# Second pass walks the w1 column groups backwards and reuses the turning-point group; w1 block sums move from GpSimd to the Vector engine

A Trainium2 kernel in raw Bass, reviewed for correctness before it was run.

## The reference

~~~python
import numpy as np
import jax
import jax.numpy as jnp
def _softmax(x, axis=-1):
    return jax.nn.softmax(x, axis=axis)
def _gelu(x):
    return jax.nn.gelu(x, approximate=True)
def _silu(x):
    return jax.nn.silu(x)
def _sigmoid(x):
    return jax.nn.sigmoid(x)
def _layernorm(x, axis=-1, eps=1e-05):
    m = jnp.mean(x, axis=axis, keepdims=True)
    v = jnp.var(x, axis=axis, keepdims=True)
    return (x - m) / jnp.sqrt(v + eps)
def _scatter_add(tgt, idx, src, axis=0):
    return tgt.at[idx].add(src)
def _segment_sum(src, seg, n):
    return jax.ops.segment_sum(src, seg, n)
kernel_name = 'mk_adaln_ffn_d1_seqx_r4_7f282e'
def setup_inputs(seed: int=0):
    np.random.seed(seed)
    _w = jnp.asarray
    def _rec_inputs():
        import jax
        import jax.numpy as jnp
        _rk = jax.random.key(seed)
        x = -7.109e-05 + 0.9999 * jax.random.normal(jax.random.fold_in(_rk, 1), (32, 64, 1024), jnp.float32)
        _lenS = 64 - jax.random.randint(jax.random.fold_in(_rk, 7), (32,), 0, max(1, 64 // 4) + 1, jnp.int32)
        _lenS2 = 64 - jax.random.randint(jax.random.fold_in(_rk, 8), (32,), 0, max(1, 64 // 4) + 1, jnp.int32)
        itok_B_0_15 = jax.random.randint(jax.random.fold_in(_rk, 11), (32,), 0, 16, jnp.int32)
        return (x, itok_B_0_15)
    x, itok_B_0_15 = _rec_inputs()
    def _L0_cond_setup():
        import jax, jax.numpy as jnp
        import numpy as np
        B, C, T = (64, 64, 1024)
        S, D = (16, 64)
        key = jax.random.key(seed)
        k1, k2, k3 = jax.random.split(key, 3)
        x = jax.random.normal(k1, (B, C, T), dtype=jnp.float32)
        condition = jax.random.randint(k2, (B,), 0, S, dtype=jnp.int64)
        bound = float(np.sqrt(6.0 / C))
        weights = jax.random.uniform(k3, (S, C, D), dtype=jnp.float32, minval=-bound, maxval=bound)
        return {'x': x, 'condition': condition, 'weights': weights}
    _L0_cond_all = _L0_cond_setup()
    _L0_cond_in = {k: v for k, v in _L0_cond_all.items() if k in ('weights',)}
    del _L0_cond_all
    def _L0_ffn_setup():
        import jax, jax.numpy as jnp
        import numpy as np
        B, S, D, F = (4, 512, 1024, 4096)
        key = jax.random.key(seed)
        k = jax.random.split(key, 5)
        scale_in = 1.0 / np.sqrt(D)
        scale_out = 1.0 / np.sqrt(F)
        return {'input': jax.random.normal(k[0], (B, S, D), dtype=jnp.float32), 'inter_w': jax.random.normal(k[1], (D, F), dtype=jnp.float32) * scale_in, 'inter_b': jax.random.normal(k[2], (F,), dtype=jnp.float32) * 0.02, 'output_w': jax.random.normal(k[3], (F, D), dtype=jnp.float32) * scale_out, 'output_b': jax.random.normal(k[4], (D,), dtype=jnp.float32) * 0.02}
    _L0_ffn_all = _L0_ffn_setup()
    _L0_ffn_in = {k: v for k, v in _L0_ffn_all.items() if k in ('inter_w', 'inter_b', 'output_w', 'output_b')}
    del _L0_ffn_all
    return {'x': x, 'itok_B_0_15': itok_B_0_15, 'L0_cond_weights': _L0_cond_in['weights'], 'L0_ffn_inter_w': _L0_ffn_in['inter_w'], 'L0_ffn_inter_b': _L0_ffn_in['inter_b'], 'L0_ffn_output_w': _L0_ffn_in['output_w'], 'L0_ffn_output_b': _L0_ffn_in['output_b']}
def reference(x, itok_B_0_15, L0_cond_weights, L0_ffn_inter_w, L0_ffn_inter_b, L0_ffn_output_w, L0_ffn_output_b):
    import jax
    import jax.numpy as jnp
    def _L0_cond_ref(x, condition, weights):
        import jax, jax.numpy as jnp
        import numpy as np
        B, C, T = (64, 64, 1024)
        S, D = (16, 64)
        W = weights[condition]
        return jnp.einsum('bct,bcd->bdt', x, W)
    def _L0_ffn_ref(input, inter_w, inter_b, output_w, output_b):
        import jax, jax.numpy as jnp
        import numpy as np
        B, S, D, F = (4, 512, 1024, 4096)
        h = jax.nn.gelu(jnp.einsum('bsd,df->bsf', input, inter_w) + inter_b, approximate=True)
        out = jnp.einsum('bsf,fd->bsd', h, output_w) + output_b
        return out
    x = x + _L0_ffn_ref(_L0_cond_ref(x, itok_B_0_15, L0_cond_weights), L0_ffn_inter_w, L0_ffn_inter_b, L0_ffn_output_w, L0_ffn_output_b)
    return x
_drawn_inputs = setup_inputs
def setup_inputs(seed=0):
    import zlib
    import numpy as np
    out = dict(_drawn_inputs(seed))
    spreads = {}
    factors = {'L0_ffn_inter_b': 5.585, 'L0_ffn_output_b': 3.976}
    for name, (base, spread) in spreads.items():
        noise = np.random.default_rng([zlib.crc32(name.encode()), seed]).standard_normal(out[name].shape)
        drawn = base * np.exp(spread * noise) if base else spread * noise
        out[name] = jnp.asarray(drawn.astype(out[name].dtype))
    for name, factor in factors.items():
        out[name] = (out[name] * factor).astype(out[name].dtype)
    return out
~~~

## The kernel before

This version passed the check below.

Parts that the change does not touch are left out, as marked.

~~~python
from contextlib import ExitStack
import concourse.bass as bass
from concourse import mybir
F32 = mybir.dt.float32
F32R = mybir.dt.float32r
I32 = mybir.dt.int32
ALU = mybir.AluOpType
ACT = mybir.ActivationFunctionType
P = 128
BANK = 512
KIB = 1024
BASE = 1152
PRODUCTS = 7
FRESH = (0, 1, 5)
ROLE = (0, 1, 0, 1, 0, 1, 0)
RANK = 26
TARGETS = ((("10", 1),), (("01", 1),), (("30", -1),), (("00", 1), ("30", 1)), (("00", -1),),
           (("31", 1),), (("30", 1), ("31", 1)), (("21", -1),), (("01", -1),), (("31", -1),),
           (("20", -1), ("30", -1), ("31", -1)), (("30", -1),), (("10", 1), ("31", 1)), (), (("00", -1),), (("20", -1),),
           (("00", 1), ("01", 1), ("10", -1), ("11", -1)), (("01", -1), ("11", 1)), (("10", 1), ("11", 1)), (("21", 1),),
           (("20", 1),), (("00", -1), ("30", -1)), (("11", -1), ("21", 1)), (("11", -1), ("21", 1)), (("10", -1),),
           (("21", -1),))
FRESH2 = (0, 1, 6, 7, 8, 10, 17, 18, 19, 20, 21, 25)
P_PART = (0, 1, 15, 16, 4, None, 3, None, 5, None, 6, 7, None, None, 8, 6, 9, 10, 11, 12, None, 2, 13, 12, 14, 13)
Q_PART = (None, None, None, None, None, 0, None, 1, None, 2, 3, 4, 3, 5, None, 6, None, 3, 7, 8, 7, None, 7, None, None, 9)
P_PARTS, Q_PARTS = 17, 10
SUM_0 = (15, 16, 4)
SUM_2 = (3,)
BUFFER = (0, 1, 0, 0, 3, 0, 2, 0, 1, 2, 0, 6, 5, 2, 1, 4, 3, 0, 2, 5, 0, 3, 0, 2, 1, 0)
MIX = {2: 0, 3: 1, 6: 2, 5: 3, 7: 4, 9: 5, 10: 6, 11: 7, 13: 8, 17: 9, 14: 10, 18: 11, 20: 12, 21: 13, 22: 14, 23: 15, 24: 16, 25: 17}
# ... lines 31 to 33 left out
def build(nc, x, itok, cond_w, w1, b1, w2, b2, out):
    B, C, D = x.shape
    SETS = cond_w.shape[0]
    F = w1.shape[1]
    PER = P // C
    PASSES = 2
    TILES = B // PER // PASSES
    KB = D // P
    KH = KB // 2
    GROUP = 512
    NG = F // GROUP
    GROUPS = PASSES * NG
    CHUNKS = 2 * PRODUCTS
    S1STEPS = GROUPS * CHUNKS
    KS = NG
    RING = 3
    WARM = 11
    HRING = 5
    PAIRS = RANK * KS // 2
    TB = 4
    NPART = 10
# ... lines 55 to 60 left out
    p_mem = nc.dram_tensor("p_mem", [P_PARTS, NG // 2, P, 2, BANK], F32, kind="Internal").ap()
    q_mem = nc.dram_tensor("q_mem", [Q_PARTS, NG // 2, P, 2, BANK], F32, kind="Internal").ap()
    y_raw_mem = nc.dram_tensor("y_raw_mem", [KH, P, 4, BANK], F32, kind="Internal").ap()
    y_mem = nc.dram_tensor("y_mem", [PRODUCTS, P, 2, KH, BANK], F32, kind="Internal").ap()
    with ExitStack() as ctx:
        def at(name, kib, shape, dt=F32):
            return nc.alloc_sbuf_tensor_at(name, [P, *shape], dt, offset=BASE + int(kib * KIB))
        def sem(name):
            return ctx.enter_context(nc.semaphore(name))
        w2_buf = [at(f"w2_buf{i}", k, [KS, BANK]) for i, k in enumerate((0, 16, 32, 48, 96, 128, 200))]
        OUT = {b: at(f"out{b}", k, [TB, BANK]) for b, k in
               (("10", 64), ("01", 72), ("30", 80), ("00", 88), ("31", 144), ("21", 152), ("20", 184), ("11", 192))}
        y = [at(f"y{i}", 16 * i, [2, KH, BANK], F32R) for i in range(PRODUCTS)]
        y_whole = {i: at(f"y_whole{i}", 16 * i + 8, [KH, BANK]) for i in (2, 3, 4, 5, 6)}
        b11 = t1_y = y_whole[2]
        b22 = y_whole[3]
        b12 = t3_y = y_whole[4]
        b21 = y_whole[5]
        t2_y = t4_y = y_whole[6]
        w1_raw = [at("w1_raw0", 112, [KB, GROUP]), at("w1_raw1", 128, [KB, GROUP])]
        c11, c12, c22, c21 = (at(n, 144 + 4 * i, [2, BANK]) for i, n in enumerate(("c11", "c12", "c22", "c21")))
        g11, g12, g22, g21 = (at(n, 184 + 4 * i, [2, BANK]) for i, n in enumerate(("g11", "g12", "g22", "g21")))
        x1 = [at(f"x1_{j}", k, [D]) for j, k in enumerate((128, 132, 136, 140, 156, 216, 200, 184))]
        lhs = [at(f"lhs{i}", 160 + 4 * i, [2, BANK], F32R) for i in range(RING)]
        rhs = [at(f"rhs{i}", 172 + 4 * i, [2, BANK], F32R) for i in range(RING)]
        s4_w, s1_w, s2_w = (at(n, 172 + 4 * i, [KH, 2 * P]) for i, n in enumerate(("s4_w", "s1_w", "s2_w")))
        x0 = at("x0", 172, [TILES, D])
        y1_stage = [at(f"y1_stage{i}", 188 + 4 * i, [KB, P]) for i in range(2)]
        h_raw = [at(f"h_raw{i}", k, [2, BANK]) for i, k in enumerate((112, 116, 120, 124, 216))]
        part = [at(f"part{i}", 200 + 2 * i, [BANK]) for i in range(NPART)]
        y1_in = at("y1_in", 184, [4, BANK])
        y1_out = [at(f"y1_out{i}", 192 + 4 * i, [2, BANK], F32R) for i in range(2)]
        cond_all = at("cond_all", 204, [SETS, C])[0:C]
        wdiag = at("wdiag", 208, [PASSES * TILES, P])
        b1_rows = at("b1_rows", 220, [P])
        b1_col = at("b1_col", 220.5, [F // P])
        itok_sb = at("itok_sb", 221, [B], I32)
        ones = at("ones", 96, [2 * P])
        table_ahead = at("table_ahead", 221.25, [8])
        ps = ctx.enter_context(nc.psum_tensor("ps", [P, 8, BANK], F32))
        itok_in = sem("itok_in")
# ... lines 102 to 155 left out
        def by_runs(columns):
            return columns.rearrange("p (b a) -> p a b", a=2)
        def runs(kept):
            return kept.rearrange("p (a b) -> p a b", a=2)
        def by_pairs(kept):
            return kept.rearrange("p (a b) -> p b a", a=2)
        def blk(b):
            return slice(b * P, (b + 1) * P)
        def step1(n, c):
            return n * CHUNKS + c
        def step2(t, q=0):
            return S1STEPS + t * KS + q
        def rhs_n(t, q=0):
            return t * KS + q
        def bank1(n, role, p):
            return 4 * (n % 2) + 2 * role + p
        def bank2(t, tb):
            return 4 * (t % 2) + tb
        def w1_part(n, c):
            i, p = divmod(c, 2)
            raw = w1_raw[n % 2]
            lo, hi = slice(p * P, (p + 1) * P), slice((2 + p) * P, (3 + p) * P)
            return (raw[:, 0:KH, lo], s1_w[:, :, lo], s2_w[:, :, lo], s4_w[:, :, lo],
                    raw[:, 0:KH, hi], raw[:, KH:KB, lo], raw[:, KH:KB, hi])[i]
        def split1(s, part):
            return lhs[s % RING][:, part, :].rearrange("p (k f) -> p k f", k=KH)
        def w2_part(t, q):
            return w2_buf[BUFFER[t]][:, q, :]
        def h_part(t, q):
            return h_raw[(t * KS + q) // 2 % HRING][:, q % 2, :]
        def summed(n):
            return P_PART[2 * n // KS] is not None and Q_PART[2 * n // KS] is not None
        def sums(n):
            return sum(summed(i) for i in range(n % HRING, n + 1, HRING))
        def blocks(n):
            return (c11, c12, c22, c21) if n < NG - 1 else (g11, g12, g22, g21)
        def kept(k, n):
            first, second = {4: (32, 16), 7: (16, 0), 8: (32, 0)}.get(k, (16, 16))
            return first * min(n, NG) + second * max(n - NG, 0)
        def wait_kept(engine, k, n):
            if n > NG and k == 8:
# ... lines 197 to 201 left out
        def y1_item(n, c):
            slot = 6 * (n - 1) + c // 2 - 1
            kb, i = divmod(slot, PRODUCTS + 2)
            return kb * PRODUCTS + i - 2 if 0 < n < NG - 1 and c in range(2, CHUNKS, 2) and i >= 2 else None
        ALL_ACT, ALL_DVE = 10, 6
        BEHIND = (1, 1, 3, 3, 5, 5, 7, 9)
        def which(engine, i):
            return engine.value_load(itok_sb[0:1, i:i + 1], min_val=0, max_val=SETS - 1)
        def pick(i, number):
            j, s = divmod(i, PER)
            rows = slice(s * C, (s + 1) * C)
            return wdiag[rows, j:j + 1, rows], cond_all[:, bass.ds(number, 1), :]
        def out_of(dram, b):
            i, n = int(b[0]), int(b[1])
            return dram[i // 2, :, TB * (i % 2):TB * (i % 2 + 1), n * BANK:(n + 1) * BANK]
        ENDS = (slice(0, BANK // 2), slice(BANK // 2, BANK))
        LAST = RANK - 1
        ADDED = adds(LAST - 1)
        @block.sync
        def _(sp):
            def load_w1(n):
                i, g = n % 2, n % NG
                if n >= 2:
                    sp.wait_ge(lhs_lo, step1(n - 2, CHUNKS))
                for k in range(2):
                    cols = slice(0, GROUP)
                    if n == 0 and k == 0:
                        sp.dma_start(w1_raw[0][:, 0:KH, 0:2 * P], w1_v[:, 0:KH, 0:2 * P]).then_inc(a11_in, 16)
                        cols = slice(2 * P, GROUP)
                    sp.dma_start(w1_raw[i][:, k * KH:(k + 1) * KH, cols],
                                 w1_v[:, k * KH:(k + 1) * KH, g * GROUP + cols.start:g * GROUP + cols.stop]).then_inc(w1_in[i][k], 16)
            def keep(mem, i, n, tile, done):
                g = n % NG
                sp.dma_start(mem[i, g // 2, :, g % 2, :], tile).then_inc(done, 16)
            def keep_part(mem, i, n, k):
                sp.wait_ge(part_made[k], n + 1)
                keep(mem, i, n, part[k][:], part_kept[k])
            def keep_first(n, c):
                h11, h12, h22, h21 = blocks(n)
                if c == 0:
                    sp.wait_ge(c12_gelu, 2 * n + 2)
                    keep(p_mem, 13, n, h12[:, 1, :], c12_kept)
                    sp.wait_ge(c22_gelu, 2 * n + 2)
                    keep(p_mem, 14, n, h22[:, 1, :], c22_kept)
                if c == 1:
# ... lines 247 to 292 left out
            def load_y(i):
                if i == 0:
                    for k in range(2):
                        sp.wait_ge(y1_kept[k], 16 * KH * PRODUCTS // 2)
                sp.wait_ge(step_done, step1(NG - 1, 2 * i + 2))
                sp.dma_start(y[i][:].bitcast(F32), y_mem[i]).then_inc(y_in[i], 16)
            def load_h(n):
                t, u = divmod(n, KS // 2)
                if n >= HRING:
                    sp.wait_ge(lhs_lo, step2(0, 2 * (n - HRING) + 2))
                mem, i = (p_mem, P_PART[t]) if P_PART[t] is not None else (q_mem, Q_PART[t])
                sp.dma_start(h_raw[n % HRING][:], mem[i, u]).then_inc(h_in[n % HRING], 16)
# ... lines 305 to 315 left out
            for j in range(2, TILES):
                sp.dma_start(x0[:, j, :], x_tok[0, :, j, :]).then_inc(x0_in[j], 16)
            load_w1(0)
            for j in range(TILES):
                if j == TILES - 2:
                    sp.wait_ge(cond_done, 2 * KB)
                sp.dma_start(x1[j][:], x_tok[1, :, j, :]).then_inc(x1_in[j], 16)
            for j in range(TILES):
                sp.wait_ge(y1_taken, 2 * (j + 1))
                n, cols = j // TB, blk(j % TB)
                for k in range(2):
                    sp.dma_start(y_raw_mem[:, :, 2 * k + n, cols].rearrange("k p t -> p k t"),
                                 y1_stage[j % 2][:, k * KH:(k + 1) * KH, :]).then_inc(y1_staged[j % 2], 16)
                if j == TB:
                    load_w1(1)
            for n in range(GROUPS):
                for c in range(CHUNKS):
                    if c == (4 if n == NG else 0) and 0 < n < GROUPS - 1:
                        load_w1(n + 1)
                    if 0 < n <= NG:
                        keep_first(n - 1, c)
                    elif n > NG:
                        keep_second(n - 1, c)
                    if (n, c) == (1, 2):
                        for i in range(2):
                            sp.wait_ge(y1_staged[i], 32 * TB)
                        sp.dma_start(y1_in[:], y_raw_mem[0]).then_inc(y1_back, 16)
                    if y1_item(n, c) is not None:
                        keep_y1(y1_item(n, c))
                    if n == NG - 1 and c in range(4, CHUNKS, 2):
                        load_y(c // 2 - 2)
                    if n == NG and c in (0, 2):
                        load_y(5 + c // 2)
                    if n == GROUPS - 1:
                        if c == 2:
                            sp.wait_ge(lhs_lo, step1(n - 1, CHUNKS))
                            wait_kept(sp, 0, NG)
                            for i in range(HRING - 1):
                                load_h(i)
                        if c in (4, 6, 8):
                            sp.wait_ge(step_done, step1(n, c - 2))
                            load_w2(c // 2 - 2, ("20", "11", "10")[c // 2 - 2])
                        if c == 12:
                            sp.wait_ge(step_done, step1(n, c - 2))
                            load_x("10")
            for n in range(HRING - 1, PAIRS):
                if n == 4:
                    for c in range(4):
                        keep_second(GROUPS - 1, c)
                    sp.wait_ge(step_done, step1(GROUPS - 1, 8))
                    load_w2(3, "30")
                    sp.wait_ge(c11_kept, 32 * NG)
                    wait_kept(sp, 8, GROUPS)
                    wait_kept(sp, 9, GROUPS)
                if n == 5:
                    keep_second(GROUPS - 1, 4)
# ... lines 372 to 380 left out
                if n == 9:
                    sp.wait_ge(step_done, step1(GROUPS - 1, 12))
                    load_x("30")
                if n == 11:
# ... lines 385 to 389 left out
                if n == 16:
                    sp.wait_ge(c11_gelu, 2 * GROUPS)
                    sp.wait_ge(c12_gelu, 2 * GROUPS)
                    sp.wait_ge(c22_gelu, 2 * GROUPS)
                    load_x("31")
                if n == 18:
                    sp.wait_ge(step_done, step1(GROUPS - 1, CHUNKS))
                    load_w2(4, "01")
                if n == 20:
                    for k in range(NPART):
                        wait_kept(sp, k, GROUPS)
                    sp.wait_ge(g11_kept, 16 * NG)
                    sp.wait_ge(g22_kept, 16 * NG)
                if n == 21:
                    sp.wait_ge(lhs_lo, step1(GROUPS - 1, CHUNKS))
                    load_w2(5, "21")
                if n == 26:
# ... lines 407 to 446 left out
            for tb in range(TB):
                sp.wait_ge(acc_added, ADDED + 2 + tb)
                cols = slice(0, BANK) if tb < TB - 1 else ENDS[0]
                sp.dma_start(out_of(out_tok, "21")[:, tb, cols], OUT["21"][:, tb, cols]).then_inc(out_done, 16)
            sp.wait_ge(out_done, 16 * (7 + TB))
            sp.wait_ge(out_ended, 16)
        @block.gpsimd
        def _(pool):
            nc.gpsimd.memset(wdiag[0:C, :, C:P], 0.0).then_inc(wdiag_zero, 1)
            nc.gpsimd.memset(wdiag[C:P, :, 0:C], 0.0).then_inc(wdiag_zero, 1)
            pool.wait_ge(itok_in, 16)
            number = which(pool, 0)
            pool.wait_ge(cond_in, 32)
            for i in range(0, TILES * PER, 3):
                to, of = pick(i, which(pool, i) if i > 0 else number)
                nc.gpsimd.tensor_copy(to, of).then_inc(picked[0], 1)
            pool.wait_ge(picked[0], 6)
            def picks1(first_j, end_j):
                for i in range((TILES + first_j) * PER, (TILES + end_j) * PER):
                    to, of = pick(i, which(pool, i))
                    nc.gpsimd.tensor_copy(to, of).then_inc(picked1, 1)
                pool.wait_ge(picked1, end_j * PER)
            def sum_part(i, n, k, done):
                g = n % NG
                pool.dma_start(p_mem[i, g // 2, :, g % 2, :], part[k][:], accum_op=ALU.add).then_inc(done, 16)
            def sum_0(n):
                if n == NG:
                    for k in (4, 6, 8):
                        wait_kept(pool, k, NG)
                pool.wait_ge(part_made[8], n + 1)
                for i in SUM_0:
                    sum_part(i, n, 8, summed_0)
            def sum_2(n):
                pool.wait_ge(part_made[7], n + 1)
                for i in SUM_2:
                    sum_part(i, n, 7, summed_2)
            picks1(0, TILES)
            for n in range(GROUPS):
                raw = w1_raw[n % 2]
                a11, a12 = raw[:, 0:KH, 0:2 * P], raw[:, KH:KB, 0:2 * P]
                a21, a22 = raw[:, 0:KH, 2 * P:4 * P], raw[:, KH:KB, 2 * P:4 * P]
                if n >= NG + 2:
                    sum_0(n - 2)
                if n == 0:
                    pool.wait_ge(a11_in, 16)
                for k in range(2):
                    pool.wait_ge(w1_in[n % 2][k], 16 * (n // 2 + 1))
                if n == 1:
                    pool.wait_ge(y_split, 2 * PRODUCTS)
                if n > 0:
                    pool.wait_ge(lhs_lo, step1(n - 1, 4))
                else:
                    pool.wait_ge(cond_done, KB)
                    pool.wait_ge(lhs_lo, 2)
                nc.gpsimd.tensor_tensor(s1_w[:], a21, a22, ALU.add).then_inc(s_made[0], 1)
                pool.wait_ge(lhs_lo, step1(n - 1, 6) if n > 0 else 4)
                pool.wait_ge(s_made[0], n + 1)
                nc.gpsimd.tensor_tensor(s2_w[:], s1_w[:], a11, ALU.subtract).then_inc(s_made[1], 1)
                pool.wait_ge(lhs_lo, step1(n - 1, 8) if n > 0 else 6)
                pool.wait_ge(s_made[1], n + 1)
                nc.gpsimd.tensor_tensor(s4_w[:], a12, s2_w[:], ALU.subtract).then_inc(s_made[3], 1)
                nc.gpsimd.tensor_tensor(a21, a11, a21, ALU.subtract).then_inc(s_made[2], 1)
                if n >= NG + 2:
                    sum_2(n - 2)
            for n in range(GROUPS - 2, GROUPS):
                sum_0(n)
                sum_2(n)
            def add_b2(b):
                cols = slice(int(b[1]) * BANK, (int(b[1]) + 1) * BANK)
                if b in B2_LATER:
                    pool.wait_ge(acc_added, adds({"10": 0, "01": 1}[b]))
                else:
                    pool.wait_ge(x_in[b], 16)
                for tb in range(TB):
                    pool.dma_start(OUT[b][:, tb, :], b2[cols].partition_broadcast(P), accum_op=ALU.add).then_inc(b2_in[b], 16)
            def add_second(n):
                t, u = divmod(n, KS // 2)
                pool.wait_ge(h_in[n % HRING], 16 * (n // HRING + 1))
                pool.dma_start(h_raw[n % HRING][:], q_mem[Q_PART[t], u], accum_op=ALU.add).then_inc(h_sum[n % HRING], 16)
            for b in ("30", "10", "00", "01", "31", "21", "20"):
                add_b2(b)
            for k in range(NPART):
                wait_kept(pool, k, GROUPS)
            pool.wait_ge(g11_kept, 16 * NG)
            for n in range(PAIRS):
                if n == 60:
# ... lines 533 to 536 left out
        def _(pe):
            def cond(n):
                for j in range(n * TB, (n + 1) * TB):
                    pe.wait_ge(x0_half[j] if j < 2 else x0_in[j], 16)
                    for e in range(3):
                        pe.wait_ge(picked[e], len(range(e, PER * (j + 1), 3)))
                    for kb in range(KB):
                        if j < 2 and kb == KH:
                            pe.wait_ge(x0_in[j], 16)
                        if j == TB:
                            pe.wait_ge(kept_dve if kb % 2 else kept_act, kb // 2 + 1)
                        last = nc.tensor.matmul(ps[:, kb, blk(j - n * TB)], x0[:, j, blk(kb)], wdiag[:, j, :],
                                                start=True, stop=True)
                        if j == n * TB + TB - 1:
                            last.then_inc(cond_done, 1)
            def cond1(j):
                pe.wait_ge(x1_in[j], 16)
# ... lines 554 to 564 left out
            def first(n, c):
# ... lines 566 to 570 left out
                elif i == 0 and n == 0:
                    pe.wait_ge(kept_dve if p else kept_act, KH + 1)
                elif i == 0:
                    pe.wait_ge(y1_taken, 2 * TILES)
                if i == 1 and n == 0:
                    pe.wait_ge(kept_dve if p else kept_act, KH + 2)
                if i == 1 and n >= 2:
                    pe.wait_ge(c11_added, 2 * (n - 2) + p + 1)
# ... lines 579 to 588 left out
                if n == NG and p == 0:
                    pe.wait_ge(y_in[i], 16)
                pe.wait_ge(lhs_lo, s + 1)
                hi, lo = split1(s, 0), split1(s, 1)
                for k in range(KH):
                    if (n, p) == (0, 0) and k % 2 == 0:
                        pe.wait_ge(y_split, 2 * i + k // 2 + 1)
                    for u, (w, part) in enumerate(((hi, 0), (hi, 1), (lo, 0))):
                        last = nc.tensor.matmul(ps[:, bank, :], w[:, k, :], by_pairs(y[i][:, part, k, :]),
# ... lines 598 to 600 left out
            def second(t, q):
                s, r = step2(t, q), rhs_n(t, q) % RING
                pe.wait_ge(lhs_lo, s + 1)
                pe.wait_ge(rhs_lo, rhs_n(t, q) + 1)
                for tb in range(TB):
                    if q == 0 and t >= 2 and tb % 2 == 0:
                        pe.wait_ge(acc_added, adds(t - 3) + (tb // 2 + 1) * len(TARGETS[t - 2]))
                    if q == 0 and t < 2 and tb == 0:
                        pe.wait_ge(c21_gelu, 2 * (GROUPS - 1 + t))
                        pe.wait_ge(c11_added, 2 * (GROUPS - 1 + t))
                    for u, (a, w) in enumerate(((0, 0), (0, 1), (1, 0))):
                        last = nc.tensor.matmul(ps[:, bank2(t, tb), :], lhs[s % RING][:, a, blk(tb)], by_pairs(rhs[r][:, w, :]),
# ... lines 613 to 615 left out
            def last_two():
                t, q = LAST, KS - 2
                s, r = step2(t, q), rhs_n(t, q)
                pe.wait_ge(lhs_lo, s + 2)
                pe.wait_ge(rhs_lo, r + 2)
                for tb in range(TB):
# ... lines 622 to 650 left out
        def _(act):
            def y_keep(n):
                for kb in ((0, 2, 4, 6), (0, 2, 4, 5, 6, 7))[n]:
                    act.wait_ge(cond_done, n * KB + kb + 1)
                    to = ((b11, b12), (b21, b22))[kb // KH][n]
                    nc.scalar.activation(runs(to[:, kb % KH, :]), by_runs(ps[:, kb, :]), ACT.Copy).then_inc(kept_act, 1)
# ... lines 657 to 663 left out
            def y_high(i):
                for u in range(2):
                    if i in (0, 3, 5):
                        act.wait_ge(kept_act, {0: u + 1, 3: ALL_ACT, 5: ALL_ACT}[i])
                        act.wait_ge(kept_dve, {0: u + 1, 3: ALL_DVE, 5: ALL_DVE}[i])
                    else:
                        act.wait_ge(y_t, 2 * (0, 1, 2, 0, 3, 0, 4)[i] + u - 1)
                    whole = (b11, t1_y, t2_y, b22, t3_y, b21, t4_y)[i]
                    half = slice(2 * u, 2 * u + 2)
                    nc.scalar.activation(y[i][:, 0, half, :], whole[:, half, :], ACT.Copy).then_inc(y_hi, 1)
            def high1(n, c):
                i, p = divmod(c, 2)
                s = step1(n, c)
                if s >= RING:
                    act.wait_ge(step_done, s - RING + 1)
                if i == 0 and n == 0:
                    act.wait_ge(a11_in, 16)
                elif i in (0, 5, 6):
                    act.wait_ge(w1_in[n % 2][i != 0], 16 * (n // 2 + 1))
                else:
                    act.wait_ge(s_made[(None, 0, 1, 3, 2)[i]], n + 1)
                nc.scalar.activation(split1(s, 0), w1_part(n, c), ACT.Copy).then_inc(lhs_hi, 1)
            def copy1(n, c, p, to, copied):
                act.wait_ge(step_done, step1(n, c) + 1)
                nc.scalar.activation(to[:, p, :], ps[:, bank1(n, ROLE[c // 2], p), :], ACT.Copy).then_inc(copied, 1)
            def gelu(n, m, p, to, of, made):
                col = 4 * (n % NG) + 2 * m + p
                nc.scalar.activation(to[:, p, :], of, ACT.Gelu_apprx_tanh, bias=b1_col[:, col:col + 1]).then_inc(made, 1)
            def gelu_c11(n, p):
                act.wait_ge(c11_added, 2 * n + p + 1)
                if n >= NG:
                    act.wait_ge(part_made[7], n)
                    act.wait_ge(c11_kept, 32 * NG)
                if n > NG:
                    act.wait_ge(g11_kept, 16 * (n - NG))
                gelu(n, 0, p, blocks(n)[0], c11[:, p, :], c11_gelu)
            def gelu_c21(n, p):
                act.wait_ge(step_done, step1(n, 12 + p) + 1)
                if 0 < n and p == 0:
                    act.wait_ge(part_made[7], n)
                    act.wait_ge(c21_kept, 16 * min(n, NG))
                gelu(n, 1, p, blocks(n)[3], ps[:, bank1(n, 0, p), :], c21_gelu)
            def negate(n, k, of, of_made):
                act.wait_ge(of_made, 2 * n + 2 if k == 8 or n >= NG else 2 * n + 1)
                wait_kept(act, k, n)
                nc.scalar.activation(part[k][:], of, ACT.Copy, scale=-1.0).then_inc(part_made[k], 1)
# ... lines 710 to 723 left out
            def within(n, c):
# ... lines 725 to 743 left out
                if c in (10, 11):
                    p = c - 10
                    act.wait_ge(c12_added, 2 * n + p + 1)
                    if (n, c) == (NG - 1, 10):
                        for k in range(2):
                            act.wait_ge(y1_kept[k], 16 * KH * PRODUCTS // 2)
                    if n >= NG:
                        act.wait_ge(part_made[7], n)
# ... lines 752 to 826 left out
        def _(dve):
            def y_keep(n):
                for kb in ((1, 3, 5, 7), (1, 3))[n]:
                    dve.wait_ge(cond_done, n * KB + kb + 1)
                    to = ((b11, b12), (b21, b22))[kb // KH][n]
                    nc.vector.tensor_copy(runs(to[:, kb % KH, :]), by_runs(ps[:, kb, :])).then_inc(kept_dve, 1)
            def y_low(i):
                whole = (b11, t1_y, t2_y, b22, t3_y, b21, t4_y)[i]
                for u in range(2):
                    dve.wait_ge(y_hi, 2 * i + u + 1)
                    half = slice(2 * u, 2 * u + 2)
                    nc.vector.tensor_tensor(y[i][:, 1, half, :], whole[:, half, :], y[i][:, 0, half, :].bitcast(F32),
                                            ALU.subtract).then_inc(y_split, 1)
            def t1_sum(u):
                dve.wait_ge(kept_act, KH + 1 + u)
                dve.wait_ge(kept_dve, KH + 1 + u)
                half = slice(2 * u, 2 * u + 2)
                nc.vector.tensor_tensor(t1_y[:, half], b12[:, half], b11[:, half], ALU.subtract).then_inc(y_t, 1)
            def y_sum(to, a, b):
                for u in range(2):
                    half = slice(2 * u, 2 * u + 2)
                    nc.vector.tensor_tensor(to[:, half], a[:, half], b[:, half], ALU.subtract).then_inc(y_t, 1)
            def low1(n, c):
                s = step1(n, c)
                dve.wait_ge(lhs_hi, s + 1)
                nc.vector.tensor_tensor(split1(s, 1), w1_part(n, c), split1(s, 0).bitcast(F32),
                                        ALU.subtract).then_inc(lhs_lo, 1)
            def add1(n, c, p, tile, added):
                dve.wait_ge(step_done, step1(n, c) + 1)
                bank = bank1(n, ROLE[c // 2], p)
                nc.vector.tensor_tensor(tile[:, p, :], ps[:, bank, :], tile[:, p, :], ALU.add).then_inc(added, 1)
            def add_c11(n, p):
                dve.wait_ge(s1_copied, 2 * n + p + 1)
                add1(n, 10 + p, p, c11, c11_added)
            def begin(k, n, a, b, op):
                wait_kept(dve, k, n)
                nc.vector.tensor_tensor(part[k][:], a, b, op).then_inc(part_begun, 1)
            def combine(k, n, a, b, op):
                wait_kept(dve, k, n)
                nc.vector.tensor_tensor(part[k][:], a, b, op).then_inc(part_made[k], 1)
            def trail_first(n, c):
                q11, q12, q22, q21 = blocks(n)
# ... lines 869 to 934 left out
            def low2(t, q):
                s, r = step2(t, q), rhs_n(t, q) % RING
                dve.wait_ge(lhs_hi, s + 1)
                nc.vector.tensor_tensor(lhs[s % RING][:, 1, :], h_part(t, q), lhs[s % RING][:, 0, :].bitcast(F32),
                                        ALU.subtract).then_inc(lhs_lo, 1)
                dve.wait_ge(rhs_hi, rhs_n(t, q) + 1)
                nc.vector.tensor_tensor(runs(rhs[r][:, 1, :]), by_runs(w2_part(t, q)), runs(rhs[r][:, 0, :]).bitcast(F32),
                                        ALU.subtract).then_inc(rhs_lo, 1)
            def add2(t, i):
# ... lines 944 to 952 left out
                if sign > 0:
                    nc.vector.tensor_tensor(to, of, to, ALU.add).then_inc(acc_added, 1)
                else:
                    nc.vector.tensor_tensor(to, to, of, ALU.subtract).then_inc(acc_added, 1)
            def mix(t, u, to, a, b, op):
                pair = slice(2 * u, 2 * u + 2)
                dve.wait_ge(mixed, 4 * MIX[t] + u)
                nc.vector.tensor_tensor(w2_buf[to][:, pair], w2_buf[a][:, pair], w2_buf[b][:, pair], op).then_inc(mixed, 1)
            def mix_w2(w, u):
                if w == 0:
# ... lines 963 to 1013 left out
            def y1_sum(kb, n):
# ... lines 1015 to 1017 left out
                if n in (1, 3):
                    dve.wait_ge(y1_t, 4 * kb + (1 if n == 1 else 3))
                if n in (0, 1, 3):
                    dve.wait_ge(y1_split, kb * PRODUCTS + (1, 2, 0, 6)[n])
                nc.vector.tensor_tensor(y1_in[:, to, :], y1_in[:, a, :], y1_in[:, b, :], ALU.subtract).then_inc(y1_t, 1)
            def y1_low(kb, i):
                item = kb * PRODUCTS + i
                dve.wait_ge(y1_hi, item + 1)
                o = y1_out[item % 2]
                nc.vector.tensor_tensor(runs(o[:, 1, :]), by_runs(y1_in[:, (0, 0, 0, 3, 1, 2, 2)[i], :]), runs(o[:, 0, :]).bitcast(F32),
                                        ALU.subtract).then_inc(y1_split, 1)
            nc.vector.memset(ones[:], 1.0).then_inc(ones_made, 1)
            dve.wait_ge(itok_in, 16)
            number = which(dve, 2)
            dve.wait_ge(cond_in, 32)
            for i in range(2, TILES * PER, 3):
                to, of = pick(i, which(dve, i) if i > 2 else number)
                nc.vector.tensor_copy(to, of).then_inc(picked[2], 1)
            dve.wait_ge(b1_in, 16)
            for k in range(P // 32):
                rows = slice(32 * k, 32 * (k + 1))
                nc.vector.transpose(b1_col[rows, :], b1_rows[0:F // P, rows]).then_inc(b1_ready, 1)
            y_keep(0)
            y_low(0)
            low1(0, 0)
            y_keep(1)
            t1_sum(0)
            low1(0, 1)
            t1_sum(1)
            y_low(1)
            for n in range(GROUPS):
                for c in range(CHUNKS):
                    if n > 0 or c >= 2:
                        low1(n, c)
                    if n == 0:
                        if c == 3:
                            dve.wait_ge(kept_act, ALL_ACT)
                            dve.wait_ge(y_t, 2)
                            y_sum(t2_y, b22, t1_y)
                            y_low(2)
                        if c == 5:
                            y_sum(t3_y, b22, b12)
                            y_low(3)
                        if c == 7:
                            y_low(4)
                            y_sum(t4_y, b21, t2_y)
                        if c in (9, 11):
                            y_low({9: 5, 11: 6}[c])
                    if 0 < n <= NG:
                        trail_first(n - 1, c)
                    elif n > NG:
                        trail_second(n - 1, c)
                    within(n, c)
# ... lines 1071 to 1091 left out
            for e, cols in enumerate(ENDS):
                dve.wait_ge(tile_done, TB + e)
                nc.vector.tensor_tensor(last_block[:, TB - 1, cols], last_block[:, TB - 1, cols],
                                        ps[:, bank2(LAST - e, TB - 1), cols], ALU.subtract).then_inc(acc_added, 1)
_INS = ["x", "itok_B_0_15", "L0_cond_weights", "L0_ffn_inter_w", "L0_ffn_inter_b", "L0_ffn_output_w", "L0_ffn_output_b"]
def kernel(**inputs):
# ... lines 1098 to 1103 left out
    for name in _INS:
        a = _np.ascontiguousarray(inputs[name])
        arrays[f"in_{name}_dram"] = a
        args.append(nc.dram_tensor(f"in_{name}_dram", a.shape, _mybir.dt.from_np(a.dtype), kind="ExternalInput").ap())
    out = nc.dram_tensor("out_dram", arrays["in_x_dram"].shape, F32, kind="ExternalOutput").ap()
# ... lines 1109 to 1112 left out
~~~

## The change

The second token pass now visits the eight w1 column groups in reverse. Its first group therefore reuses the raw weights and sums that the first pass left in SBUF, and its second group reloads only the quarter that was overwritten in place. The Strassen sums of w1 (`s1_w`, `s2_w`, `s4_w` and the in-place a21) are computed on the Vector engine between its low-part subtractions, which leaves GpSimd only the accumulating DMAs in that phase. The two raw buffers swap addresses so that the last two groups still release SBUF in the order the second stage expects.

~~~diff
--- before.py
+++ after.py
@@ -76,12 +76,12 @@
         b22 = y_whole[3]
         b12 = t3_y = y_whole[4]
         b21 = y_whole[5]
         t2_y = t4_y = y_whole[6]
-        w1_raw = [at("w1_raw0", 112, [KB, GROUP]), at("w1_raw1", 128, [KB, GROUP])]
+        w1_raw = [at("w1_raw0", 128, [KB, GROUP]), at("w1_raw1", 112, [KB, GROUP])]
         c11, c12, c22, c21 = (at(n, 144 + 4 * i, [2, BANK]) for i, n in enumerate(("c11", "c12", "c22", "c21")))
         g11, g12, g22, g21 = (at(n, 184 + 4 * i, [2, BANK]) for i, n in enumerate(("g11", "g12", "g22", "g21")))
-        x1 = [at(f"x1_{j}", k, [D]) for j, k in enumerate((128, 132, 136, 140, 156, 216, 200, 184))]
+        x1 = [at(f"x1_{j}", k, [D]) for j, k in enumerate((112, 116, 120, 124, 156, 216, 200, 184))]
         lhs = [at(f"lhs{i}", 160 + 4 * i, [2, BANK], F32R) for i in range(RING)]
         rhs = [at(f"rhs{i}", 172 + 4 * i, [2, BANK], F32R) for i in range(RING)]
         s4_w, s1_w, s2_w = (at(n, 172 + 4 * i, [KH, 2 * P]) for i, n in enumerate(("s4_w", "s1_w", "s2_w")))
         x0 = at("x0", 172, [TILES, D])
@@ -166,15 +166,25 @@
         def step2(t, q=0):
             return S1STEPS + t * KS + q
         def rhs_n(t, q=0):
             return t * KS + q
+        def columns_of(n):
+            return n if n < NG else 2 * NG - 1 - n
+        def raw_of(n):
+            return columns_of(n) % 2
+        def w1_loads(n, k):
+            if n <= NG:
+                return min(n, NG - 1) // 2 + 1
+            return NG // 2 + (n - NG + 1) // 2 - (k if n % 2 else 0)
+        def sums_up_to(n):
+            return n + 1 if n < NG else n
         def bank1(n, role, p):
             return 4 * (n % 2) + 2 * role + p
         def bank2(t, tb):
             return 4 * (t % 2) + tb
         def w1_part(n, c):
             i, p = divmod(c, 2)
-            raw = w1_raw[n % 2]
+            raw = w1_raw[raw_of(n)]
             lo, hi = slice(p * P, (p + 1) * P), slice((2 + p) * P, (3 + p) * P)
             return (raw[:, 0:KH, lo], s1_w[:, :, lo], s2_w[:, :, lo], s4_w[:, :, lo],
                     raw[:, 0:KH, hi], raw[:, KH:KB, lo], raw[:, KH:KB, hi])[i]
         def split1(s, part):
@@ -219,9 +229,15 @@
         ADDED = adds(LAST - 1)
         @block.sync
         def _(sp):
             def load_w1(n):
-                i, g = n % 2, n % NG
+                i, g = raw_of(n), columns_of(n)
+                if n == NG + 1:
+                    sp.wait_ge(lhs_lo, step1(NG - 2, CHUNKS))
+                    cols = slice(2 * P, GROUP)
+                    sp.dma_start(w1_raw[i][:, 0:KH, cols],
+                                 w1_v[:, 0:KH, g * GROUP + cols.start:g * GROUP + cols.stop]).then_inc(w1_in[i][0], 16)
+                    return
                 if n >= 2:
                     sp.wait_ge(lhs_lo, step1(n - 2, CHUNKS))
                 for k in range(2):
                     cols = slice(0, GROUP)
@@ -230,9 +246,9 @@
                         cols = slice(2 * P, GROUP)
                     sp.dma_start(w1_raw[i][:, k * KH:(k + 1) * KH, cols],
                                  w1_v[:, k * KH:(k + 1) * KH, g * GROUP + cols.start:g * GROUP + cols.stop]).then_inc(w1_in[i][k], 16)
             def keep(mem, i, n, tile, done):
-                g = n % NG
+                g = columns_of(n)
                 sp.dma_start(mem[i, g // 2, :, g % 2, :], tile).then_inc(done, 16)
             def keep_part(mem, i, n, k):
                 sp.wait_ge(part_made[k], n + 1)
                 keep(mem, i, n, part[k][:], part_kept[k])
@@ -329,10 +345,15 @@
                 if j == TB:
                     load_w1(1)
             for n in range(GROUPS):
                 for c in range(CHUNKS):
-                    if c == (4 if n == NG else 0) and 0 < n < GROUPS - 1:
-                        load_w1(n + 1)
+                    if c == 0 and 0 < n < GROUPS - 1:
+                        if n < NG - 1:
+                            load_w1(n + 1)
+                        elif n == NG - 1:
+                            load_w1(NG + 1)
+                        elif n > NG:
+                            load_w1(n + 1)
                     if 0 < n <= NG:
                         keep_first(n - 1, c)
                     elif n > NG:
                         keep_second(n - 1, c)
@@ -466,9 +487,9 @@
                     to, of = pick(i, which(pool, i))
                     nc.gpsimd.tensor_copy(to, of).then_inc(picked1, 1)
                 pool.wait_ge(picked1, end_j * PER)
             def sum_part(i, n, k, done):
-                g = n % NG
+                g = columns_of(n)
                 pool.dma_start(p_mem[i, g // 2, :, g % 2, :], part[k][:], accum_op=ALU.add).then_inc(done, 16)
             def sum_0(n):
                 if n == NG:
                     for k in (4, 6, 8):
@@ -480,36 +501,9 @@
                 pool.wait_ge(part_made[7], n + 1)
                 for i in SUM_2:
                     sum_part(i, n, 7, summed_2)
             picks1(0, TILES)
-            for n in range(GROUPS):
-                raw = w1_raw[n % 2]
-                a11, a12 = raw[:, 0:KH, 0:2 * P], raw[:, KH:KB, 0:2 * P]
-                a21, a22 = raw[:, 0:KH, 2 * P:4 * P], raw[:, KH:KB, 2 * P:4 * P]
-                if n >= NG + 2:
-                    sum_0(n - 2)
-                if n == 0:
-                    pool.wait_ge(a11_in, 16)
-                for k in range(2):
-                    pool.wait_ge(w1_in[n % 2][k], 16 * (n // 2 + 1))
-                if n == 1:
-                    pool.wait_ge(y_split, 2 * PRODUCTS)
-                if n > 0:
-                    pool.wait_ge(lhs_lo, step1(n - 1, 4))
-                else:
-                    pool.wait_ge(cond_done, KB)
-                    pool.wait_ge(lhs_lo, 2)
-                nc.gpsimd.tensor_tensor(s1_w[:], a21, a22, ALU.add).then_inc(s_made[0], 1)
-                pool.wait_ge(lhs_lo, step1(n - 1, 6) if n > 0 else 4)
-                pool.wait_ge(s_made[0], n + 1)
-                nc.gpsimd.tensor_tensor(s2_w[:], s1_w[:], a11, ALU.subtract).then_inc(s_made[1], 1)
-                pool.wait_ge(lhs_lo, step1(n - 1, 8) if n > 0 else 6)
-                pool.wait_ge(s_made[1], n + 1)
-                nc.gpsimd.tensor_tensor(s4_w[:], a12, s2_w[:], ALU.subtract).then_inc(s_made[3], 1)
-                nc.gpsimd.tensor_tensor(a21, a11, a21, ALU.subtract).then_inc(s_made[2], 1)
-                if n >= NG + 2:
-                    sum_2(n - 2)
-            for n in range(GROUPS - 2, GROUPS):
+            for n in range(NG, GROUPS):
                 sum_0(n)
                 sum_2(n)
             def add_b2(b):
                 cols = slice(int(b[1]) * BANK, (int(b[1]) + 1) * BANK)
@@ -678,17 +672,17 @@
                     act.wait_ge(step_done, s - RING + 1)
                 if i == 0 and n == 0:
                     act.wait_ge(a11_in, 16)
                 elif i in (0, 5, 6):
-                    act.wait_ge(w1_in[n % 2][i != 0], 16 * (n // 2 + 1))
+                    act.wait_ge(w1_in[raw_of(n)][i != 0], 16 * w1_loads(n, int(i != 0)))
                 else:
-                    act.wait_ge(s_made[(None, 0, 1, 3, 2)[i]], n + 1)
+                    act.wait_ge(s_made[(None, 0, 1, 3, 2)[i]], sums_up_to(n))
                 nc.scalar.activation(split1(s, 0), w1_part(n, c), ACT.Copy).then_inc(lhs_hi, 1)
             def copy1(n, c, p, to, copied):
                 act.wait_ge(step_done, step1(n, c) + 1)
                 nc.scalar.activation(to[:, p, :], ps[:, bank1(n, ROLE[c // 2], p), :], ACT.Copy).then_inc(copied, 1)
             def gelu(n, m, p, to, of, made):
-                col = 4 * (n % NG) + 2 * m + p
+                col = 4 * columns_of(n) + 2 * m + p
                 nc.scalar.activation(to[:, p, :], of, ACT.Gelu_apprx_tanh, bias=b1_col[:, col:col + 1]).then_inc(made, 1)
             def gelu_c11(n, p):
                 act.wait_ge(c11_added, 2 * n + p + 1)
                 if n >= NG:
@@ -850,8 +844,39 @@
                 s = step1(n, c)
                 dve.wait_ge(lhs_hi, s + 1)
                 nc.vector.tensor_tensor(split1(s, 1), w1_part(n, c), split1(s, 0).bitcast(F32),
                                         ALU.subtract).then_inc(lhs_lo, 1)
+            def sum_w1(n, k):
+                raw = w1_raw[raw_of(n)]
+                a11, a12 = raw[:, 0:KH, 0:2 * P], raw[:, KH:KB, 0:2 * P]
+                a21, a22 = raw[:, 0:KH, 2 * P:4 * P], raw[:, KH:KB, 2 * P:4 * P]
+                if n > 0 and k in (1, 2, 4):
+                    dve.wait_ge(lhs_lo, step1(n - 1, {1: 4, 2: 6, 4: 8}[k]))
+                if k == 1:
+                    if n == 0:
+                        dve.wait_ge(cond_done, KB)
+                        dve.wait_ge(a11_in, 16)
+                    for half in range(2):
+                        dve.wait_ge(w1_in[raw_of(n)][half], 16 * w1_loads(n, half))
+                    nc.vector.tensor_tensor(s1_w[:], a21, a22, ALU.add).then_inc(s_made[0], 1)
+                if k == 2:
+                    dve.wait_ge(s_made[0], sums_up_to(n))
+                    nc.vector.tensor_tensor(s2_w[:], s1_w[:], a11, ALU.subtract).then_inc(s_made[1], 1)
+                if k == 4:
+                    dve.wait_ge(s_made[1], sums_up_to(n))
+                    nc.vector.tensor_tensor(s4_w[:], a12, s2_w[:], ALU.subtract).then_inc(s_made[3], 1)
+                if k == 3:
+                    dve.wait_ge(s_made[0], sums_up_to(n))
+                    nc.vector.tensor_tensor(a21, a11, a21, ALU.subtract).then_inc(s_made[2], 1)
+            def sums_within(n, c):
+                if n == 0 and c in (2, 4, 6):
+                    sum_w1(0, {2: 2, 4: 4, 6: 3}[c])
+                if n == 0 and c in (12, 13):
+                    sum_w1(1, c - 11)
+                if n == 1 and c in (1, 4):
+                    sum_w1(1, {1: 4, 4: 3}[c])
+                if 0 < n < GROUPS - 1 and n != NG - 1 and c in (6, 7, 8, 10):
+                    sum_w1(n + 1, {6: 1, 7: 2, 8: 4, 10: 3}[c])
             def add1(n, c, p, tile, added):
                 dve.wait_ge(step_done, step1(n, c) + 1)
                 bank = bank1(n, ROLE[c // 2], p)
                 nc.vector.tensor_tensor(tile[:, p, :], ps[:, bank, :], tile[:, p, :], ALU.add).then_inc(added, 1)
@@ -1043,13 +1068,15 @@
             y_keep(1)
             t1_sum(0)
             low1(0, 1)
             t1_sum(1)
+            sum_w1(0, 1)
             y_low(1)
             for n in range(GROUPS):
                 for c in range(CHUNKS):
                     if n > 0 or c >= 2:
                         low1(n, c)
+                    sums_within(n, c)
                     if n == 0:
                         if c == 3:
                             dve.wait_ge(kept_act, ALL_ACT)
                             dve.wait_ge(y_t, 2)
~~~

## The check

The check is the build for the chip, then a run in the instruction-level simulator with its race detector on. The run must end, and the outputs must be finite and agree with the reference within bounds. The ways it can end:

A. it passes
B. a data race: two accesses to the same memory (SBUF, PSUM or DRAM) that nothing orders, a PSUM bank conflict among them
C. a semaphore race: a wait that different increments can meet, or an increment or clear that is not ordered with a wait and can change what the wait sees
D. deadlock or hang: instructions wait on each other for ever, whether the build finds the cycle, the simulator stops, or the run times out
E. NaN or inf turns up in an output or on the way
F. wrong values: finite, but they differ from the reference by more than the check allows
G. a read of memory that was never written or still holds another tile's data, or an access out of bounds
H. the build refuses the kernel: no space, an operand or instruction that the hardware rules do not allow, or a check of the builder such as low-precision accumulation
I. the chip stops the program with an error

## The review, before the run

NG = 8, GROUPS = 16, CHUNKS = 14.

**Load counts.** `raw_of` gives 0,1,…,0,1 for n = 0..7, then 1,0,1,0,…,0 for n = 8..15.
- Raw 1 is loaded for n = 1,3,5,7,10,12,14. `w1_loads` gives 4 at n = 8, then 5, 6, 7.
- Raw 0, half 0, is loaded for 0,2,4,6,9,11,13,15. The waits at n = 9, 11, 13, 15 are 5, 6, 7, 8.
- Half 1 skips n = 9, and its waits are 4, 5, 6, 7.
- Every wait equals the increments issued. Each load waits on `lhs_lo` of the last group that used the buffer, so two loads never share a semaphore in flight.

**Partial reload at n = 9.** Only a21 was overwritten (`a21 = a11 - a21`). Raw 0 still holds a11, a12 and a22 of column group 6. The reload waits for `step1(NG - 2, CHUNKS)`, after the last read of the old a21. Group 8 reads raw 1 with a11-a21 already in place, which is what chunk pair i = 4 wants.

**Sum counts.** Sums are issued for n = 0..7 and 9..15. `sums_up_to` is n+1 up to 7 and n from 8 on, so group 8 waits for 8 and group 9 for 9. This matches all four `s_made` semaphores.

**Hazards on the sums.**
- Overwriting s1, s2 and s4 waits for `lhs_lo` at 4, 6 and 8 of the previous group. The matching `low1` calls are already issued at c = 6, 7, 8.
- The Trainium skill's VectorE page warns that same-engine read-after-write needs a semaphore. s2, s4 and the in-place a21 each wait on the relevant `s_made`.
- Old s2 read by the previous s4 is closed through `s_made[3]`, ACT, `lhs_hi` and `low1(n,6)`.
- x0 under the sums is covered by `cond_done, KB`.

**Address swap.** Group 14 uses raw 1 at 112 KiB, and `h_raw` 0..3 land there after `step1(14, CHUNKS)`. Group 15 uses raw 0 at 128, and `w2_buf5` lands there after all `lhs_lo`. x1 tiles 0..3 moved to 112 with raw 1, and `load_w1(1)` still follows `y1_taken` ≥ 10.

**Column index.** `gelu`'s bias column, `keep`, `sum_part` and the load all use `columns_of`, so h lands at its true column for both passes. Visible second-stage waits are totals (`wait_kept(sp, 8, GROUPS)`, `32 * NG`), so reverse production is harmless there.

**DRAM accumulation.** `sum_0(8)` now adds into column 7, written only one group earlier. It waits `wait_kept(pool, k, NG)` for k = 4, 6, 8, which are whole-pass totals. For part 3 (`sum_2`) the first-pass writer is not shown. It is safe if that writer is one of those three. It is also safe if it is k = 7, c11 or c21, through their reuse waits.

**Deadlock.** The Vector engine now needs group n+1's load at (n,6) instead of (n+1,0).
- SP issues that load at (n,0), after its keeps of group n-2. Those keeps should depend only on work of iteration n-1.
- For n = 1 the wait is at (0,12). `load_w1(1)` needs five tiles taken, and `BEHIND` places the fifth behind chunk 5.
- In group 0, s1 follows `t1_sum(1)`, which needs ACT's `y_keep(1)`. The old version already needed that function's first item before s1. s2 and s4 come no later than before.
- s3 at (0,6) now follows `y_low(3)`. That is safe unless ACT issues `high1(0,8)` before `y_high(3)`, which is unlikely.

**Numerics.** The same fp32 operations run in another place. Shapes are [128, 4, 256] throughout, and all inputs start at partition 0.

Least trust: the Vector engine's new early waits against the hidden ACT and SP schedules, then part 3's first writer.

Chances: A 81, B 6, C 2, D 6, E 0, F 3, G 1, H 1, I 0.

Forecast: A.

## The result

The version passed the check. It also gave the right result on a Trainium2 chip.

## Which parts matter

Each of these was run through the same check:

- the change without its part at lines 470 to 511 (from `g = n % NG`) of the kernel before: failed with a data race ("RaceCondition: Single-core race (core 0) / WRITE(s1_w_101) without proper synchronization with prior op WRITE(s1_w_101) which is DVE instruction #23, but this WRITE is only synchronized with DVE instructions through #21. / Prior Instruction I-10867 : DVE TensorTensor wait:S[w1_in01]>=16 out=[dt.float32@s1_w_101_set:[[1024, 128], [1, 1024]]] in=[dt.float32@w1_raw0_76_set+256:[[4096, 128], [512, 4], [1, 256]], dt.float32@w1_raw0_76_set+2304:[[4096, 128], [512, 4], [1, 256]]] op=AluOpType.add  update:S[s_made1]++1")
- the change without its part at lines 682 to 690 (from `act.wait_ge(w1_in[n % 2][i != 0], 16 * (n // 2 + 1))`) of the kernel before: deadlocked ("DeadlockException: Deadlock detected! / simulate(): machine quiescent with 32 timeline(s) still parked — deadlock: /   core 0 I-11484: parked on SemWait { wait: SyncWait { sync_type: semaphore, id: 207, ant_name: Some("lhs_hi"), wait_mode: sem_ge_imm, wait_value: Some(115), wait_reg: None }, receive_overhead_ns: 7 }")
- the change without its part at lines 854 to 1052 (from `def add1(n, c, p, tile, added):`) of the kernel before: deadlocked ("DeadlockException: Deadlock detected! / simulate(): machine quiescent with 8 timeline(s) still parked — deadlock: /   core 0 I-10689: parked on SemWait { wait: SyncWait { sync_type: semaphore, id: 207, ant_name: Some("lhs_hi"), wait_mode: sem_ge_imm, wait_value: Some(3), wait_reg: None }, receive_overhead_ns: 7 }")

## Why

**Group 8, which makes no sums.** At n = 8 `columns_of` is 7, so `raw_of` is 1. Raw 1 and the three sum tiles still hold what group 7 used. `sums_within` excludes n = NG - 1, so each `s_made` stands at 8 when group 8 starts, and `sums_up_to(8)` is 8.

The run without the ACT part shows what one count too many does. There ACT's `high1(8, 2)` asks for `s_made[0]` ≥ n + 1 = 9. The Vector engine is parked on `lhs_hi` ≥ 115, and `step1(8, 2) + 1` = 115, so this is `low1(8, 2)`. The ninth increment comes from `sum_w1(9, 1)`, which the Vector engine issues only at (8, 6), later in its own order. Each engine waits for the other. The old load waits did not stop it earlier: `high1(8, 0)` asks for 80 on `w1_in[0][0]`, which the load for group 9, issued by SP at (7, 0), supplies.

**One maker of the sums.** Without its GpSimd part, the old loop still writes `s1_w` beside the Vector engine, and the detector reports two unordered writes. The prior op waits for `w1_in01` ≥ 16 and reads raw 0, so it is `sum_w1(0, 1)`. The coverage through #21 fits: GpSimd waits for `lhs_lo` ≥ 2, which `low1(0, 1)` gives, and `t1_sum(1)` and `sum_w1(0, 1)` follow as the next two instructions.

Without the Vector engine's part nobody makes the sums. `low1(0, 2)` then waits for `lhs_hi` ≥ 3, while `high1(0, 2)` waits for a first `s_made[0]`.

**Overwriting the sum tiles.** `sum_w1` waits for `lhs_lo` at `step1(n - 1, {1: 4, 2: 6, 4: 8}[k])`. `low1` waits for `lhs_hi` first, so this covers the reads of the old tile in `high1` and `low1`. The reads of the old s1 and s2 by the last s2 and s4 sums are covered by the `lhs_hi` waits of `low1(n - 1, 4)` and `low1(n - 1, 6)`, which come earlier in the Vector engine's order: ACT's `high1` of those chunks waits for the `s_made` of those sums. At c = 6, 7 and 8 the matching `low1` calls are already issued, so the wait cannot block itself. Issuing a sum before those calls would park the engine on its own later work (not run).

**The partial reload.** Only a21 of raw 0 was overwritten in place. Group 9 reloads that quarter after `step1(NG - 2, CHUNKS)` = 98. Half 1 gets no increment there, and `- (k if n % 2 else 0)` takes that into account: at n = 9 the waits are 5 and 4 loads. Without that term half 1 would wait for a fifth load, which belongs to group 11 and is held until group 9 ends. That would be a deadlock (not run).

**The address swap.** Group 14 now uses raw 1. `h_raw` 0 to 3 start at 112 KiB after `lhs_lo` ≥ `step1(14, CHUNKS)`, so raw 1 must lie there. At the old addresses they would land on the raw buffer that group 15 reads (not run). The load `load_w2(5, "21")`, into `w2_buf5` at 128 by its index, waits for `lhs_lo` ≥ `step1(GROUPS - 1, CHUNKS)`, the end of the first stage.

**Columns.** The load, `keep`, `sum_part` and the GELU bias all use `columns_of`. Keeping `n % NG` in any one of them would mix columns, which gives wrong values (not run).

**What is not settled.** Each part run stops at its first failure, two of them in group 0. They say nothing alone about the column index, the reload, the swap or the `lhs_lo` guards; those rest on the counts above and on the full run. The order of the accumulating DMAs on part 3 depends on lines left out, and only the passing run speaks for it.

## On a chip

The simulator's pass would leave open real timing. One hazard to look for on a chip is a Vector instruction reading what the one before it wrote, which the Trainium skill's VectorE page reports as stale without a semaphore; here the code waits on `s_made` between the dependent sums. The version also gave the right result on a Trainium2 chip, though that result alone does not show how much slack the orderings have.

## The review in hindsight

The forecast was right. The deciding step was the count of sums: "Sums are issued for n = 0..7 and 9..15", with group 8 waiting for 8 and group 9 for 9. The run with the old ACT waits fails at that very group, at `low1(8, 2)`. The load counts, including "Half 1 skips n = 9", also hold when counted again.

The review put its least trust in the Vector engine's earlier waits and in part 3's first writer. It said openly that both hang on lines that are left out, and gave conditions under which they are safe; the passing run closes them. The remark that `y_high(3)` was unlikely to come after `high1(0, 8)` was a guess about ACT's order, and it was marked as one. No real flaw stands out.

## What to carry to other kernels

When a trip reuses what an earlier trip left in memory and skips its producer, recount every wait on that producer's semaphore from that trip on; here one count too many at group 8 deadlocked. When work moves to another engine, check that the old maker is gone and that the new one issues each result before its own first wait that depends on it. Two of the part runs show a move that is only half made: two makers raced on `s1_w`, and with no maker the pipeline stopped at its third step.
